# A change to a kernel

A Trainium2 kernel in raw Bass. Each change is traced through the code before it is run; then its result is given, and at the end why.

## The kernel

This version passes the check below. Parts that the changes do not touch are left out, as marked.

~~~python
import concourse.bass as bass
from concourse import mybir
from contextlib import ExitStack
f32 = mybir.dt.float32
f32r = mybir.dt.float32r
i32 = mybir.dt.int32
u32 = mybir.dt.uint32
u8 = mybir.dt.uint8
ALU = mybir.AluOpType
ACT = mybir.ActivationFunctionType
AX = mybir.AxisListType.X
P = 128
SEQ, LEN = 32, 32
TOK = SEQ * LEN
TILES = TOK // P
HALVES = 2
HT = TILES // HALVES
HW = HT * P
BPT = P // LEN
C_EXP, C_PAIRS = 8, 4
C_BLK = C_PAIRS + 1
F_EXP, F_PAIRS = 16, 8
F_BLK = F_PAIRS + 1
F_GROUPS, F_TOPK, F_SCALE = 4, 4, 2.5
HEADS, DH = 16, 64
HB = HEADS // 2
KEYS = LEN + 1
M_EXP, M_FF = 8, 512
M_BLK = M_FF // P
POSN = 2 * LEN - 1
ATT_SCALE = 8.0
MASKED = -1e30
LN_EPS = 1e-5
NORM_EPS = 1e-12
TINY = 2e-38
PAD = 96
C0, F0, Q0 = 0, 2 * C_BLK * P, 2 * C_BLK * P + 2 * F_BLK * P
WCOLS = Q0 + HEADS * DH
V_LNG, V_LNB, V_B1, V_B2, V_GN = 0, 8, 16, 48, 56
V_ROWS = 57
def two_layers(nc, a, out):
    comb_c_dram = nc.dram_tensor("comb_c", [C_EXP, TOK], f32, kind="Internal").ap()
    comb_f_dram = nc.dram_tensor("comb_f", [F_EXP, TOK], f32, kind="Internal").ap()
    gate_m_dram = nc.dram_tensor("gate_m", [M_EXP, TOK], f32, kind="Internal").ap()
    bias_dram = nc.dram_tensor("rel_bias", [HEADS, LEN, LEN], f32, kind="Internal").ap()
    ctx = ExitStack()
    with ctx:
        def sb(name, shape, dt=f32):
            return ctx.enter_context(nc.sbuf_tensor(name, shape, dt))
        def sem(name):
            return ctx.enter_context(nc.semaphore(name))
# ... lines 52 to 65 left out
        base_bias = sb("base_bias", [P, HEADS, LEN])
        v_diag = sb("v_diag", [P, TILES, BPT, DH])
        k_diag = sb("k_diag", [P, SEQ, 2, KEYS])
        ident = sb("ident", [P, P])
        vec_rows = sb("vec_rows", [V_ROWS, P])
        vec = sb("vec", [P, V_ROWS])
        small_rows = sb("small_rows", [SEQ + C_EXP, DH])
        wt_rows = sb("wt_rows", [C_EXP, P])
        wt_T = sb("wt_T", [P, PAD])
        wg_T = sb("wg_T", [P, PAD])
        gk = sb("gk", [P, PAD])
        router_w = sb("router_w", [P, PAD])
        router_b = sb("router_b", [P, M_EXP])
        f_bias = sb("f_bias", [P, F_EXP])
        rp_w1 = sb("rp_w1", [P, P])
        rp_w2 = sb("rp_w2", [P, HEADS])
        rp_b2 = sb("rp_b2", [HEADS, 1])
        rp_T = sb("rp_T", [P, 2, POSN])
        rp_out = sb("rp_out", [HEADS, POSN])
        pos_i = sb("pos_i", [POSN, 1], i32)
        pos = sb("pos", [POSN, 1])
        g_out = sb("g_out", [P, P])
        qk_scale = sb("qk_scale", [P, 2, DH])
        s_dup = sb("s_dup", [P, DH])
        null_b = sb("null_b", [P, HEADS])
        nv_col = sb("nv_col", [P, 1])
        nv_sel = sb("nv_sel", [P, HB, HEADS])
        nv_out = sb("nv_out", [P, P])
        pn_T = sb("pn_T", [P, P])
        mask_u8 = sb("mask_u8", [P, TILES, LEN], u8)
        mask_add = sb("mask_add", [P, TILES, LEN])
        ahead8 = sb("ahead8", [P, 8, 8])
        ahead4 = sb("ahead4", [P, 4, 4])
        iota_i = sb("iota_i", [P, F_EXP], i32)
        iota16 = sb("iota16", [P, F_EXP])
        eps = sb("eps", [P, 1])
        r_z = sb("r_z", [P, TILES, 16])
# ... lines 103 to 120 left out
        rstd = sb("rstd", [P, TILES])
        rp_mv = sb("rp_mv", [POSN, 2, 2])
        rp_st = sb("rp_st", [POSN, 6])
        rp_sd = sb("rp_sd", [POSN, 2])
        n2 = sb("n2", [P, TILES + 1, HEADS])
        rn = sb("rn", [P, TILES + 1, HEADS])
# ... lines 127 to 135 left out
        with nc.sbuf_tensor("arena1", [P, 9216], f32) as arena1:
# ... lines 137 to 143 left out
        early = att_bias[:, :, :, :].rearrange("p t h k -> p (t h k)")
        rp_rows = early[0:POSN, 0:5 * P].rearrange("p (n c) -> p n c", c=P)
        rp_h = early[0:POSN, 5 * P:7 * P].rearrange("p (n c) -> p n c", c=P)
        c_hid = arena1[:, 0:C_BLK * TOK].rearrange("p (b t) -> p b t", t=TOK)
        c_gate = arena1[:, C_BLK * TOK:(C_BLK + C_PAIRS) * TOK].rearrange("p (b t) -> p b t", t=TOK)
# ... lines 149 to 156 left out
        xc_T = arena2[:, 6464:6720].rearrange("p (r c) -> p r c", c=P)
        w2_hi = (w_hi[:, M_EXP * M_FF:WCOLS], w2b_hi[:, :])
        w2_lo = (w_lo[:, M_EXP * M_FF:WCOLS], w2b_lo[:, :])
        f_gate = arena2[:, :].rearrange("p (b t) -> p b t", t=TOK)
        m_gate = arena2[:, :].rearrange("p (b t) -> p b t", t=TOK)
# ... lines 162 to 173 left out
        ps = ctx.enter_context(nc.psum_tensor("ps", [P, 8, 512], f32))
        def bank(n):
            return ps[:, n, :]
        def split_cols(base, blocks, b):
            return lambda w: w[:, base:base + 2 * blocks * P].rearrange(
                "p (g c) -> p g c", g=2)[:, :, b * P:(b + 1) * P]
# ... lines 180 to 182 left out
        CH_F, CH_Q, CH_N = C_BLK, C_BLK + F_BLK, C_BLK + F_BLK + 2
        ld = {n: sem("ld_" + n) for n in (
            "x", "small", "vec", "wc", "wf", "wq", "cd", "fd", "wo", "kv", "gk", "rp", "att", "null",
            "comb_c", "gate_c0", "gate_c1", "comb_f", "gate_f0", "gate_f1", "bias_w", "bias_r", "w1", "w2",
            "gate_mw", "out")}
        m_gate_in = [sem(f"ld_gate_m{e}") for e in range(M_EXP)]
        ready = sem("pool_ready")
        pool_lo = sem("pool_lo")
        pool_mul = sem("pool_mul")
# ... lines 192 to 197 left out
        pool_chain = sem("pool_chain")
# ... lines 199 to 255 left out
        v_var = sem("v_var")
        v_xn = sem("v_xn")
        v_k = sem("v_k")
        v_kv = sem("v_kv")
        v_kd = sem("v_kd")
        v_nv = sem("v_nv")
        v_n2 = sem("v_n2")
        v_red = sem("v_red")
        v_qhat = sem("v_qhat")
        v_bias = sem("v_bias")
        v_max = sem("v_max")
        v_rs = sem("v_rs")
        v_pT = sem("v_pT")
        v_pn = sem("v_pn")
        v_wo = sem("v_wo")
        v_y = sem("v_y")
        v_out = sem("v_out")
        v_chain = sem("v_chain")
        block = ctx.enter_context(nc.Block())
        @block.sync
        def _(sp):
            for s in range(HALVES):
                sp.dma_start(x_tok[:, s * HT:(s + 1) * HT, :],
                             a["x"].rearrange("b s c -> (b s) c").rearrange("(t p) c -> p t c", p=P)
                             [:, s * HT:(s + 1) * HT, :]).then_inc(ld["x"], 16)
            sp.dma_start(wt_rows[:, :], a["L0_cond_wt"]).then_inc(ld["small"], 16)
            sp.dma_start(small_rows[0:SEQ, :], a["cond_64"]).then_inc(ld["small"], 16)
            sp.dma_start(small_rows[SEQ:SEQ + C_EXP, :], a["L0_cond_wg"]).then_inc(ld["small"], 16)
            cview = w_stage[:, C0:C0 + 2 * C_BLK * P].rearrange("p (g c) -> p g c", g=2)
            fview = w_stage[:, F0:F0 + 2 * F_BLK * P].rearrange("p (g c) -> p g c", g=2)
            for view, pre, n, s in ((cview, "L0_cond_", C_PAIRS, "wc"), (fview, "L0_ffn_", F_PAIRS, "wf")):
                for g, name in enumerate(("gate", "up")):
                    sp.dma_start(view[:, g, 0:n * P].rearrange("p (e m) -> p e m", m=DH),
                                 a[pre + "w_" + name].rearrange("e h m -> h e m")).then_inc(ld[s], 16)
                    sp.dma_start(view[:, g, n * P:(n + 1) * P], a[pre + "sw_" + name]).then_inc(ld[s], 16)
            sp.dma_start(c_down[:, 0:C_PAIRS, :], a["L0_cond_w_down"].rearrange("(q e) m c -> (e m) q c", e=2))\
                .then_inc(ld["cd"], 16)
            sp.dma_start(c_down[:, C_PAIRS, :], a["L0_cond_sw_down"]).then_inc(ld["cd"], 16)
            sp.dma_start(w_stage[:, Q0:WCOLS], a["L1_cond_Wq"]).then_inc(ld["wq"], 16)
            sp.dma_start(f_down[:, 0:F_PAIRS, :], a["L0_ffn_w_down"].rearrange("(q e) m c -> (e m) q c", e=2))\
                .then_inc(ld["fd"], 16)
            sp.dma_start(f_down[:, F_PAIRS, :], a["L0_ffn_sw_down"]).then_inc(ld["fd"], 16)
            sp.dma_start(w_kv[:, :], a["L1_cond_Wkv"]).then_inc(ld["kv"], 16)
            sp.dma_start(w_out[:, :, :], a["L1_cond_Wout"].rearrange("(b p) c -> p b c", p=P))\
                .then_inc(ld["wo"], 16)
            sp.wait_ge(v_combT, 1)
            sp.dma_start(comb_c_dram.rearrange("e (t k) -> (e t) k", k=P), comb_T[0:C_EXP * TILES, :])\
                .then_inc(ld["comb_c"], 16)
            sp.wait_ge(ld["comb_c"], 16)
            for s in range(HALVES):
                for e in range(2):
                    sp.dma_start(c_gate[e * DH:(e + 1) * DH, :, s * HW:(s + 1) * HW],
                                 comb_c_dram.rearrange("(q e) k -> e q k", e=2)[e, :, s * HW:(s + 1) * HW]
                                 .partition_broadcast(DH)).then_inc(ld[f"gate_c{s}"], 16)
            sp.wait_ge(v_combT, 2)
            sp.dma_start(comb_f_dram.rearrange("e (t k) -> (e t) k", k=P), comb_T[:, :])\
                .then_inc(ld["comb_f"], 16)
            sp.wait_ge(ld["comb_f"], 16)
            for s in range(HALVES):
                for e in range(2):
                    sp.dma_start(f_gate[e * DH:(e + 1) * DH, :, s * HW:(s + 1) * HW],
                                 comb_f_dram.rearrange("(q e) k -> e q k", e=2)[e, :, s * HW:(s + 1) * HW]
                                 .partition_broadcast(DH)).then_inc(ld[f"gate_f{s}"], 16)
            sp.wait_ge(v_rp, 8)
            row = rp_out[:, 0:LEN]
            skew = bass.AP(row.tensor, row.offset + LEN - 1, [list(row.ap[0]), [-1, LEN], [1, LEN]])
            sp.dma_start(bias_dram, skew).then_inc(ld["bias_w"], 16)
            sp.wait_ge(ld["bias_w"], 16)
            for s in range(BPT):
                sp.dma_start(base_bias[s * LEN:(s + 1) * LEN, :, :], bias_dram.rearrange("h i j -> i h j")).then_inc(ld["bias_r"], 16)
            sp.wait_ge(pool_lo, CH_N)
            sp.wait_ge(act_chunk, CH_N)
            w1_stage = w_stage[:, 0:M_EXP * M_FF].rearrange("p (e f) -> p e f", f=M_FF)
            sp.dma_start(w1_stage, a["L1_ffn_W1"].rearrange("e h f -> h e f")).then_inc(ld["w1"], 16)
            sp.wait_ge(pe_down, 4)
            sp.dma_start(k_tok[:, TILES, :], a["cond_64"][0, :].partition_broadcast(P)).then_inc(ld["null"], 16)
            sp.wait_ge(pool_w1, M_EXP)
            sp.wait_ge(act_w1, M_EXP)
            w2_stage = w_stage[:, 0:M_EXP * M_FF].rearrange("p (e b c) -> p e b c", e=M_EXP, c=P)
            for e in range(M_EXP):
                sp.dma_start(w2_stage[:, e], a["L1_ffn_W2"][e].rearrange("(b p) c -> p b c", p=P))\
                    .then_inc(ld["w2"], 16)
            sp.wait_ge(v_combT, 3)
            sp.dma_start(gate_m_dram.rearrange("e (t k) -> (e t) k", k=P), comb_T[0:M_EXP * TILES, :])\
                .then_inc(ld["gate_mw"], 16)
            sp.wait_ge(ld["gate_mw"], 16)
            for e in range(M_EXP):
                sp.dma_start(m_gate[:, e, :], gate_m_dram[e].partition_broadcast(P)).then_inc(m_gate_in[e], 16)
            for s in range(HALVES):
                sp.wait_ge(v_out, s + 1)
                sp.dma_start(out.rearrange("b s c -> (b s) c").rearrange("(t p) c -> p t c", p=P)
                             [:, s * HT:(s + 1) * HT, :], x_tok[:, s * HT:(s + 1) * HT, :])\
                    .then_inc(ld["out"], 16)
            sp.wait_ge(ld["out"], 32)
        @block.gpsimd
        def _(pool):
            n_chain = [0]
            def link(ins):
                n_chain[0] += 1
                ins.then_inc(pool_chain, 1)
                pool.wait_ge(pool_chain, n_chain[0])
            link(pool.memset(ident[:, :], 0.0))
            pool.affine_select(out=ident[:, :], in_=ident[:, :], compare_op=ALU.not_equal, fill=1.0, base=0,
                               pattern=[[-1, P]], channel_multiplier=1).then_inc(ready, 1)
            pool.memset(g_tok_T, 0.0).then_inc(ready, 1)
            link(pool.memset(gk[:, :], 0.0))
            link(pool.memset(router_w[:, :], 0.0))
            pool.memset(half_neg[:, :], -0.5)
            link(pool.memset(eps_t[:, :], LN_EPS))
            for t, n in ((ahead8, 8), (ahead4, 4)):
                link(pool.memset(t[:, :, :], 0.0))
                pool.affine_select(out=t[:, :, :], in_=t[:, :, :], compare_op=ALU.is_gt, fill=TINY, base=0,
                                   pattern=[[1, n], [-1, n]], channel_multiplier=0).then_inc(ready, 1)
            for t, name, rows in ((0, "L1_ffn_ln_g", 8), (8, "L1_ffn_ln_b", 8), (48, "L1_ffn_b2", 8)):
                pool.dma_start(vec_rows[t:t + rows, :], a[name]).then_inc(ld["vec"], 16)
            pool.dma_start(vec_rows[V_B1:V_B2, :], a["L1_ffn_b1"].rearrange("e (b p) -> (e b) p", p=P))\
                .then_inc(ld["vec"], 16)
            pool.dma_start(vec_rows[V_GN:V_ROWS, :], a["L1_cond_g_norm"].unsqueeze(0)).then_inc(ld["vec"], 16)
            pool.iota(pos_i[:, :], pattern=[[0, 1]], base=LEN - 1, channel_multiplier=-1).then_inc(ready, 1)
            pool.iota(iota_i[:, :], pattern=[[1, F_EXP]], base=0, channel_multiplier=0).then_inc(ready, 1)
            for n, name in enumerate(("w0", "b0", "g0", "b1", "g1")):
                src = a["L1_cond_" + name]
                src = src[0, :] if name == "w0" else src
                pool.dma_start(rp_rows[:, n, :], src.partition_broadcast(POSN)).then_inc(ld["rp"], 16)
            pool.dma_start(rp_w1[:, :], a["L1_cond_w1"]).then_inc(ld["rp"], 16)
            pool.dma_start(rp_w2[:, :], a["L1_cond_w2"]).then_inc(ld["rp"], 16)
            pool.dma_start(rp_b2[:, :], a["L1_cond_b2"].unsqueeze(1)).then_inc(ld["rp"], 16)
            pool.dma_start(gk[:, 0:F_EXP], a["L0_ffn_gate_kernel"]).then_inc(ld["gk"], 16)
            pool.dma_start(f_bias[:, :], a["L0_ffn_gate_bias"].partition_broadcast(P)).then_inc(ld["gk"], 16)
            pool.dma_start(router_w[:, 0:M_EXP], a["L1_ffn_router_W"]).then_inc(ld["gk"], 16)
            pool.dma_start(router_b[:, :], a["L1_ffn_router_b"].partition_broadcast(P)).then_inc(ld["gk"], 16)
            for n, name in enumerate(("q_scale", "k_scale")):
                pool.dma_start(qk_scale[:, n, :], a["L1_cond_" + name].partition_broadcast(P))\
                    .then_inc(ld["att"], 16)
            pool.dma_start(null_b[:, :], a["L1_cond_null_attn_bias"].partition_broadcast(P)).then_inc(ld["att"], 16)
            pool.dma_start(g_out[:, :], a["L1_cond_g_out"].partition_broadcast(P)).then_inc(ld["att"], 16)
            for s in range(BPT):
                pool.dma_start(mask_u8[s * LEN:(s + 1) * LEN, :, :],
                               a["mask_BxS_bf1"].rearrange("(t s) j -> s t j", s=BPT)[s].partition_broadcast(LEN))\
                    .then_inc(ld["att"], 16)
            for h in range(2):
                pool.dma_start(nv_col[h * DH:(h + 1) * DH, :], a["cond_64"][1, :].unsqueeze(1))\
                    .then_inc(ld["att"], 16)
            def split(n):
                pool.wait_ge(act_chunk, n + 1)
                c = chunks[n]
                pool.tensor_tensor(c(w_lo), c(w_stage), c(w_hi).bitcast(f32), ALU.subtract).then_inc(pool_lo, 1)
            for n in range(CH_N):
                split(n)
                if n == C_BLK:
                    pool.memset(k_diag[:, :, :, :], 0.0).then_inc(ready, 1)
                    pool.memset(v_diag[:, :, :, :], 0.0).then_inc(ready, 1)
                    pool.memset(nv_sel[:, :, :], 0.0).then_inc(ready, 1)
                    pool.memset(nv_out[:, :], 0.0).then_inc(ready, 1)
                    pool.memset(pn_T[:, :], 0.0).then_inc(ready, 1)
            for s in range(HALVES):
                pool.wait_ge(ld[f"gate_c{s}"], 32)
                cols = slice(s * HW, (s + 1) * HW)
                for q in (3,):
                    pool.wait_ge(v_hid, C_BLK * s + q + 1)
                    pool.tensor_tensor(c_hid[:, q, cols], c_hid[:, q, cols], c_gate[:, q, cols], ALU.mult)\
                        .then_inc(pool_mul, 1)
            for s in range(HALVES):
                cols = slice(s * HW, (s + 1) * HW)
                pool.wait_ge(ld[f"gate_f{s}"], 32)
                for q in (5, 6, 7):
                    pool.wait_ge(v_hid, 2 * C_BLK + F_BLK * s + q + 1)
                    pool.tensor_tensor(f_hid[:, q, cols], f_hid[:, q, cols], f_gate[:, q, cols], ALU.mult)\
                        .then_inc(pool_mul, 1)
            pool.wait_ge(ld["bias_r"], 16 * BPT)
            for s in range(BPT):
                b = base_bias[s * LEN:(s + 1) * LEN, :, :]
                pool.affine_select(out=b, in_=b, compare_op=ALU.is_ge, fill=MASKED, base=0,
                                   pattern=[[0, HEADS], [-1, LEN]], channel_multiplier=1).then_inc(pool_bias, 1)
                pool.wait_ge(pool_bias, s + 1)
            def rstd_of(n, cols):
                m = cols.stop - cols.start
                link(pool.tensor_tensor(var_e[:, cols], mv[:, cols, 1], eps_t[:, 0:m], ALU.add))
                pool.tensor_tensor(rstd[:, cols], var_e[:, cols], half_neg[:, 0:m], ALU.pow).then_inc(pool_rstd, 1)
            for s in range(HALVES):
                pool.wait_ge(v_var, s + 1)
                rstd_of(s, slice(s * HT, (s + 1) * HT))
            def subtract(t):
                pool.wait_ge(v_max, t + 1)
                pool.tensor_tensor(s_buf[:, t % 2], s_buf[:, t % 2],
                                   smax[:, t % 2, :].unsqueeze(2).broadcast_to([P, HEADS, KEYS]), ALU.subtract)\
                    .then_inc(pool_sub, 1)
            def probs(t):
                pool.wait_ge(v_rs, t + 1)
                if t >= 2:
                    pool.wait_ge(v_pT, t - 1)
                pool.tensor_tensor(p_buf[:, t % 2], e_buf[:, t % 2, :, 0:LEN],
                                   ssum[:, t % 2, :].unsqueeze(2).broadcast_to([P, HEADS, LEN]), ALU.mult)\
                    .then_inc(pool_prob, 1)
            def split_w1(e):
                pool.wait_ge(act_w1, e + 1)
                c = slice(e * M_FF, (e + 1) * M_FF)
                pool.tensor_tensor(w_lo[:, c], w_stage[:, c], w_hi[:, c].bitcast(f32), ALU.subtract)\
                    .then_inc(pool_w1, 1)
            def norms(t):
                pool.wait_ge(v_st, t + 1)
                rstd_of(0, slice(t, t + 1))
                pool.wait_ge(v_st2, t + 1)
                rstd_of(0, slice(t, t + 1))
# ... lines 460 to 470 left out
            def low_input(k):
                pool.wait_ge(act_xe, 2 * (k + 1))
                if k >= 2:
                    pool.wait_ge(pe_m_up, M_BLK * (k - 1))
                pool.tensor_tensor(act_lo[:, (k % 2) * HW:(k % 2 + 1) * HW], x_exp[:, k % 2],
                                   act_hi[:, (k % 2) * HW:(k % 2 + 1) * HW].bitcast(f32), ALU.subtract)\
                    .then_inc(pool_xe, 1)
            def split_w2(e):
                pool.wait_ge(act_w2, e + 1)
                pool.tensor_tensor(w2_lo[e % 2], w_stage[:, e * M_FF:(e + 1) * M_FF], w2_hi[e % 2].bitcast(f32),
                                   ALU.subtract).then_inc(pool_w2, 1)
            low_input(0)
            norms(TILES - 1)
            steps = M_EXP * HALVES
            for k in range(1, steps + 3):
                if k < steps:
                    low_input(k)
                if k % 2 and k // 2 < M_EXP:
                    split_w2(k // 2)
                if k >= 3:
                    j = k - 3
                    pool.wait_ge(v_y, j + 1)
                    if j >= 2:
                        pool.wait_ge(pool_acc, j)
                        pool.tensor_tensor(y_acc[:, j % 2], y_acc[:, j % 2], y_tmp[:, j % 2], ALU.add)\
                            .then_inc(pool_acc, 1)
                    else:
                        pool.tensor_copy(y_acc[:, j % 2], y_tmp[:, j % 2]).then_inc(pool_acc, 1)
        @block.scalar
        def _(act):
            def copy_hi(n):
                act.wait_ge(v_T, n + 1)
                cols = slice(n % 2 * HW, (n % 2 + 1) * HW)
                act.activation(act_hi[:, cols], act_T[:, cols], ACT.Copy).then_inc(act_hi_s, 1)
            def chunk(n):
                act.wait_ge(ld["wc" if n < CH_F else "wf" if n < CH_Q else "wq"], 64 if n < CH_Q else 16)
                act.activation(chunks[n](w_hi), chunks[n](w_stage), ACT.Copy).then_inc(act_chunk, 1)
            chunk(0)
# ... lines 509 to 514 left out
            def gate_copy(u):
                act.wait_ge(pe_up, u + 1)
                if u >= 2:
                    act.wait_ge(v_hid, u - 1)
                act.activation(g_sb[:, u % 2], bank(2 * (u % 2)), ACT.Copy).then_inc(act_g, 1)
            for u in range(2 * C_BLK):
# ... lines 521 to 523 left out
                if u == 5:
                    act.wait_ge(v_rp, 1)
                    act.activation(rp_sd[:, 0:1], rp_mv[:, 0, 1:2], ACT.Sqrt, bias=eps[0:POSN, :])\
                        .then_inc(act_rp, 1)
            chunk(CH_F + 10)
            for s in range(HALVES):
                copy_hi(2 + s)
            act.wait_ge(pe_log, 2)
            act.activation(r_s[:, :, :], bank(4)[:, 0:P].rearrange("p (t e) -> p t e", e=F_EXP), ACT.Sigmoid)\
                .then_inc(act_exp, 1)
            act.wait_ge(v_rp, 2)
            act.activation(rp_h[:, 1, :], rp_h[:, 0, :], ACT.Silu).then_inc(act_rp, 1)
            for u in range(2 * C_BLK, 2 * C_BLK + 2 * F_BLK):
# ... lines 537 to 539 left out
                if u == 2 * C_BLK + 6:
                    act.wait_ge(v_rp, 4)
                    act.activation(rp_sd[:, 1:2], rp_mv[:, 1, 1:2], ACT.Sqrt, bias=eps[0:POSN, :])\
                        .then_inc(act_rp, 1)
                if u == 2 * C_BLK + 8:
# ... lines 545 to 547 left out
            def q_squares(t):
                act.wait_ge(pe_q, t + 1)
                if t >= 2:
                    act.wait_ge(v_red, t - 1)
                act.activation(q_sq[:, t % 2, :], ps[:, 2 * (t % 2):2 * (t % 2) + 2, :].rearrange("p b c -> p (b c)"),
                               ACT.Square).then_inc(act_sq, 1)
                if t == 0:
                    copy_hi(5)
                act.wait_ge(v_red, t + 1)
                act.activation(rn[:, t, :], n2[:, t, :], ACT.Sqrt).then_inc(act_sqrt, 1)
            def q_turned(t):
                act.wait_ge(pe_qT, t + 1)
                act.activation(q_T[:, :, t * P:(t + 1) * P],
                               ps[:, 4 + 2 * (t % 2):6 + 2 * (t % 2), :].rearrange("p b (c k) -> p (b c) k", k=P),
                               ACT.Copy).then_inc(act_qT, 1)
# ... lines 563 to 570 left out
            def att_turned(t):
                act.wait_ge(pe_av, t + 1)
                if t >= 2:
                    act.wait_ge(pe_wo, t - 1)
                act.activation(att_T[:, t % 2].rearrange("p b (s i) -> p b s i", s=BPT),
                               ps[:, 4:6, :].rearrange("p h (s b i) -> p b (h s) i", s=2, b=HB),
                               ACT.Copy).then_inc(act_attT, 1)
            def high_w1(e):
                act.wait_ge(ld["w1"], 16)
                c = slice(e * M_FF, (e + 1) * M_FF)
                act.activation(w_hi[:, c], w_stage[:, c], ACT.Copy).then_inc(act_w1, 1)
            def exps(t):
                act.wait_ge(pool_sub, t + 1)
                if t >= 2:
                    act.wait_ge(pool_prob, t - 1)
                    act.wait_ge(v_pn, t - 1)
                act.activation(e_buf[:, t % 2], s_buf[:, t % 2], ACT.Exp).then_inc(act_pexp, 1)
            def null_turned(t):
                act.wait_ge(pe_pn, t + 1)
                if t >= 1:
                    act.wait_ge(pe_wo, t)
                act.activation(pn_T[0:HEADS, :], bank(7)[0:HEADS, 0:P], ACT.Copy).then_inc(act_pn, 1)
            def out_turned(t):
                act.wait_ge(pe_xcT, t + 1)
                if t >= 2:
                    act.wait_ge(pe_log, 2 + t - 1)
                act.activation(xc_T[:, t % 2, :], bank(7)[:, 0:P], ACT.Copy).then_inc(act_xcT, 1)
                act.activation(act_T[:, t * P:(t + 1) * P], bank(7)[:, P:2 * P], ACT.Copy).then_inc(act_xhT, 1)
            def expert_input(k):
                e, s = divmod(k, HALVES)
                act.wait_ge(act_xhT, TILES if s else HT)
                if k >= 2:
                    act.wait_ge(pool_xe, k - 1)
                act.activation(x_exp[:, k % 2], act_T[:, s * HW:(s + 1) * HW], ACT.Identity,
                               scale=vec[:, V_LNG + e:V_LNG + e + 1], bias=vec[:, V_LNB + e:V_LNB + e + 1])\
                    .then_inc(act_xe, 1)
                if k >= 2:
# ... lines 608 to 623 left out
            def high_w2(e):
                act.wait_ge(ld["w2"], 16 * M_EXP)
                if e >= 2:
                    act.wait_ge(pe_m_down, 2 * (e - 1))
                act.activation(w2_hi[e % 2], w_stage[:, e * M_FF:(e + 1) * M_FF], ACT.Copy).then_inc(act_w2, 1)
            steps = M_EXP * HALVES
            expert_input(1)
            for k in range(steps):
                e = k // HALVES
                if k == 1:
                    act.wait_ge(v_z, 2)
                    act.activation(r_s[:, :, 0:M_EXP], r_z[:, :, 0:M_EXP], ACT.Exp).then_inc(act_exp, 1)
                if k % 2 == 0:
                    high_w2(e)
                for b in range(M_BLK):
                    act.wait_ge(pe_m_up, M_BLK * k + b + 1)
                    if k >= 2:
                        act.wait_ge(v_glo, 2 * (k - 2) + b // 2 + 1)
                    c = V_B1 + e * M_BLK + b
                    act.activation(gelu[:, k % 2, b, :], bank(b), ACT.Gelu, bias=vec[:, c:c + 1])\
                        .then_inc(act_gelu, 1)
                act.wait_ge(act_gelu, M_BLK * (k + 1))
# ... lines 646 to 651 left out
        def _(pe):
            def three(dst, w, x, n=1, first=True, last=True):
                (wh, wl), (xh, xl) = w, x
                pe.matmul(dst, wh, xh, start=first, stop=False)
                pe.matmul(dst, wh, xl, start=False, stop=False)
                return pe.matmul(dst, wl, xh, start=False, stop=last)
            def half_pair(s):
                return act_hi[:, s * HW:(s + 1) * HW], act_lo[:, s * HW:(s + 1) * HW]
            pe.wait_ge(ready, 1)
            pe.wait_ge(ld["small"], 48)
            pe.transpose(bank(7)[:, 0:C_EXP], wt_rows[:, :], ident[0:C_EXP, 0:C_EXP])
# ... lines 663 to 676 left out
            def up_unit(u, base, blocks, s, b, hi_need, lo_need, ch):
                pe.wait_ge(act_hi_s, hi_need)
                pe.wait_ge(v_lo, lo_need)
                pe.wait_ge(pool_lo, ch)
                if u >= 2:
                    pe.wait_ge(act_g, u - 1)
                    pe.wait_ge(v_hid, u - 1)
                for g in range(2):
                    c = slice(base + (g * blocks + b) * P, base + (g * blocks + b + 1) * P)
                    mm = three(bank(2 * (u % 2) + g), (w_hi[:, c], w_lo[:, c]), half_pair(s))
                mm.then_inc(pe_up, 1)
            def turn_gates(n, rows):
                pe.wait_ge(v_comb, n)
                pe.transpose(bank(5)[0:rows, 0:P], comb[:, 0:rows], ident[:, :]).then_inc(pe_comb, 1)
            def rel_turn(n):
                pe.wait_ge(act_rp, 2 * n)
                pe.transpose(bank(7)[:, 256:256 + POSN], rp_h[:, 1, :], ident[0:POSN, 0:POSN]).then_inc(pe_rp, 1)
            for u in range(2 * C_BLK):
                s, b = divmod(u, C_BLK)
                up_unit(u, C0, C_BLK, s, b, s + 1, s + 1, b + 1)
                if u == 5:
                    pe.wait_ge(ld["vec"], 80)
                    pe.transpose(bank(7)[:, 128:128 + V_ROWS], vec_rows[:, :], ident[0:V_ROWS, 0:V_ROWS])\
                        .then_inc(pe_small, 1)
                if u == 6:
                    turn_gates(1, C_EXP * TILES)
            pe.wait_ge(ld["cd"], 32)
            for s in range(HALVES):
                if s == 1:
                    pe.wait_ge(v_small, 4)
                order = (C_PAIRS, 0, 1, 2, 3)
                for n, b in enumerate(order):
                    if b == C_PAIRS:
                        pe.wait_ge(v_hid, C_BLK * (s + 1))
# ... lines 711 to 716 left out
                mm.then_inc(pe_down, 1)
            pe.wait_ge(ld["gk"], 64)
            for t in range(TILES):
                pe.wait_ge(v_T, 2 + t // HT + 1)
                mm = pe.matmul(bank(4)[:, t * F_EXP:t * F_EXP + PAD], act_T[:, t * P:(t + 1) * P], gk[:, :],
                               start=True, stop=True)
            mm.then_inc(pe_log, 1)
            for j in range(2 * F_BLK):
# ... lines 725 to 729 left out
                if j == 3:
                    pe.wait_ge(v_rp, 3)
                    pe.matmul(bank(7)[0:POSN, 320:448], rp_T[:, 0, :], rp_w1[:, :], start=True, stop=True)\
                        .then_inc(pe_rp, 1)
                if j == 9:
# ... lines 735 to 741 left out
            def turn_tiles(s):
                pe.wait_ge(v_xn, s + 1)
                for t in range(HT):
                    mm = pe.transpose(bank(4 + s)[:, t * P:(t + 1) * P], xn_tok[:, s * HT + t, :], ident[:, :])
                mm.then_inc(pe_xT, 1)
# ... lines 747 to 766 left out
            def kv_rows(s):
                pe.wait_ge(ld["kv"], 16)
                pe.wait_ge(v_T, 4 + s + 1)
                for t in range(HT):
                    cols = slice((s * HT + t) * P, (s * HT + t + 1) * P)
                    mm = pe.matmul(bank(6 + s)[:, t * P:(t + 1) * P], act_T[:, cols], w_kv[:, :],
                                   start=True, stop=True)
                mm.then_inc(pe_kv, 1)
# ... lines 775 to 787 left out
            def q_turn(t):
                pe.wait_ge(v_qhat, t + 1)
                if t == 0:
                    pe.wait_ge(v_T, 5)
                if t == 1:
                    pe.wait_ge(v_kv, 1)
                if t >= 2:
                    pe.wait_ge(act_qT, t - 1)
                for b in range(HB):
                    mm = pe.transpose(bank(4 + 2 * (t % 2) + b // 4)[:, (b % 4) * P:(b % 4 + 1) * P],
                                      q_hat[:, t % 2, b * P:(b + 1) * P], ident[:, :])
                mm.then_inc(pe_qT, 1)
# ... lines 800 to 816 left out
            def scores(t):
                pe.wait_ge(act_qT, TILES)
                if t >= 2:
                    pe.wait_ge(v_max, t - 1)
                pe.wait_ge(v_kd, 1)
                for b in range(HB):
                    for s in range(BPT):
                        mm = pe.matmul(ps[s * LEN:(s + 1) * LEN, 2 * (t % 2) + b // 4,
                                          (b % 4) * 2 * KEYS:(b % 4 + 1) * 2 * KEYS],
                                       q_T[:, b, t * P + s * LEN:t * P + (s + 1) * LEN],
                                       k_diag[:, t * BPT + s].rearrange("p u k -> p (u k)"), start=True, stop=True)
                mm.then_inc(pe_sim, 1)
            def null_turn(t):
                pe.wait_ge(v_pn, t + 1)
                if t >= 2:
                    pe.wait_ge(act_xhT, t - 1)
                pe.transpose(bank(7)[0:HEADS, 0:P], p_null[:, t % 2, :], ident[:, :]).then_inc(pe_pn, 1)
            def out_turn(t):
                pe.wait_ge(act_pn, min(t + 2, TILES))
                pe.wait_ge(v_xc, t + 1)
                pe.transpose(bank(7)[:, 0:P], xc[:, t, :], ident[:, :])
                pe.wait_ge(v_xh, t + 1)
                pe.transpose(bank(7)[:, P:2 * P], xh_tok[:, t % 2, :], ident[:, :]).then_inc(pe_xcT, 1)
            def route(t):
                pe.wait_ge(act_xhT, t + 1)
                pe.wait_ge(act_pn, min(t + 3, TILES))
                pe.matmul(bank(7)[:, 256 + t * M_EXP:256 + t * M_EXP + PAD], xc_T[:, t % 2, :], router_w[:, :],
                          start=True, stop=True).then_inc(pe_log, 1)
            def values(t):
                pe.wait_ge(v_pT, t + 1)
                if t >= 1:
                    pe.wait_ge(act_attT, t)
                for s in range(BPT):
                    for h in range(2):
                        mm = pe.matmul(ps[h * DH:(h + 1) * DH, 4 + s // 2,
                                          (s % 2) * HB * LEN:(s % 2 + 1) * HB * LEN],
                                       v_diag[:, t, s, :],
                                       pT_buf[:, t % 2].rearrange("p (b u) i -> p u b i", u=2)[:, h],
                                       start=True, stop=True)
                mm.then_inc(pe_av, 1)
            def project(t):
                pe.wait_ge(act_attT, t + 1)
                pe.wait_ge(act_pn, t + 1)
                if t >= 1:
                    pe.wait_ge(v_wo, t)
                for b in range(HB):
                    pe.matmul(bank(6)[:, 0:P], att_T[:, t % 2, b, :], w_out[:, b, :], start=(b == 0), stop=False)
                pe.matmul(bank(6)[:, 0:P], pn_T[:, :], nv_out[:, :], start=False, stop=True).then_inc(pe_wo, 1)
# ... lines 865 to 876 left out
            def m_up(k):
                e = k // HALVES
                pe.wait_ge(pool_xe, k + 1)
                r = k % 2
                x = act_hi[:, r * HW:(r + 1) * HW], act_lo[:, r * HW:(r + 1) * HW]
                for b in range(M_BLK):
                    if k >= 1:
                        pe.wait_ge(act_gelu, M_BLK * (k - 1) + b + 1)
                    if k == 0:
                        pe.wait_ge(v_max, TILES)
                    c = slice(e * M_FF + b * P, e * M_FF + (b + 1) * P)
                    three(bank(b), (w_hi[:, c], w_lo[:, c]), x).then_inc(pe_m_up, 1)
# ... lines 889 to 922 left out
        def _(dve):
            n_chain = [0]
            def link(ins):
                n_chain[0] += 1
                ins.then_inc(v_chain, 1)
                dve.wait_ge(v_chain, n_chain[0])
            def turned(s, src, base, scale=None, lo=True):
                cols = slice(s * HW, (s + 1) * HW)
                if scale is None:
                    dve.tensor_copy(act_T[:, cols], src).then_inc(v_T, 1)
                else:
                    dve.tensor_scalar(act_T[:, cols], src, scale, None, ALU.mult).then_inc(v_T, 1)
                if lo:
                    dve.wait_ge(v_T, base + s + 1)
                    dve.wait_ge(act_hi_s, base + s + 1)
                    dve.tensor_tensor(act_lo[:, cols], act_T[:, cols], act_hi[:, cols].bitcast(f32), ALU.subtract)\
                        .then_inc(v_lo, 1)
# ... lines 940 to 942 left out
            dve.wait_ge(pe_small, 1)
            dve.wait_ge(ready, 2)
            dve.tensor_copy(wt_T[:, 0:C_EXP], bank(7)[:, 0:C_EXP]).then_inc(v_small, 1)
            dve.tensor_copy(g_tok_T[0:DH, :].rearrange("p (b i) -> p b i", i=LEN),
# ... lines 947 to 952 left out
            def c_unit(u):
                s, b = divmod(u, C_BLK)
                dve.wait_ge(act_g, u + 1)
                if u >= 2:
                    dve.wait_ge(v_hid, u - 1)
                link(dve.scalar_tensor_tensor(g_lk[:, u % 2], g_sb[:, u % 2], 0.01, g_sb[:, u % 2], ALU.mult, ALU.max))
                dve.tensor_tensor(c_hid[:, b, s * HW:(s + 1) * HW], g_lk[:, u % 2], bank(2 * (u % 2) + 1), ALU.mult)\
                    .then_inc(v_hid, 1)
            z, e8 = r_z[:, :, 0:8], r_s[:, :, 0:8]
            def bc(x, n=8):
                return x.unsqueeze(2).broadcast_to([P, TILES, n])
            def rank8(v):
                big = r_big[:, :].rearrange("p (t e f) -> p t e f", e=8, f=8)
                link(dve.tensor_tensor(big, v.unsqueeze(2).broadcast_to([P, TILES, 8, 8]),
                                       v.unsqueeze(3).broadcast_to([P, TILES, 8, 8]), ALU.subtract))
                link(dve.tensor_tensor(big, big, ahead8[:, :, :].unsqueeze(1).broadcast_to([P, TILES, 8, 8]),
                                       ALU.is_ge))
                link(dve.tensor_reduce(r_rank[:, :, 0:8], big, AX, ALU.add))
# ... lines 971 to 979 left out
            c_unit(1)
            dve.wait_ge(ready, 6)
            rank8(e8)
            c_unit(2)
# ... lines 984 to 990 left out
            def rp_norm(n, sig):
                dve.wait_ge(act_rp, sig)
                link(dve.reciprocal(rp_sd[:, n:n + 1], rp_sd[:, n:n + 1]))
                link(dve.tensor_scalar(rp_h[:, 0, :], rp_h[:, 0, :], rp_mv[:, n, 0:1], rp_sd[:, n:n + 1],
                                       ALU.subtract, ALU.mult))
                dve.tensor_tensor(rp_h[:, 0, :], rp_h[:, 0, :], rp_rows[:, 2 + 2 * n, :], ALU.mult).then_inc(v_rp, 1)
            dve.wait_ge(ld["rp"], 128)
            dve.tensor_copy(iota16[:, :], iota_i[:, :])
            link(dve.tensor_copy(pos[:, :], pos_i[:, :]))
# ... lines 1000 to 1006 left out
            dve.wait_ge(pe_small, 2)
            dve.tensor_copy(vec[:, :], bank(7)[:, 128:128 + V_ROWS]).then_inc(v_small, 1)
            dve.wait_ge(pe_comb, 1)
            dve.tensor_copy(comb_T[0:64, :], bank(5)[0:64, 0:P]).then_inc(v_combT, 1)
# ... lines 1011 to 1024 left out
            def f_unit(u):
                s, b = divmod(u, F_BLK)
                n = 2 * C_BLK + u
                dve.wait_ge(act_g, n + 1)
                dve.tensor_tensor(f_hid[:, b, s * HW:(s + 1) * HW], g_sb[:, n % 2], bank(2 * (n % 2) + 1), ALU.mult)\
                    .then_inc(v_hid, 1)
            f_unit(0)
            f_unit(1)
            dve.wait_ge(act_exp, 2)
            dve.wait_ge(ld["gk"], 64)
            link(dve.tensor_tensor(r_s[:, :, :], r_s[:, :, :], f_bias[:, :].unsqueeze(1).broadcast_to([P, TILES, 16]),
                                   ALU.add))
# ... lines 1037 to 1048 left out
            dve.wait_ge(pe_rp, 1)
            dve.tensor_copy(rp_T[:, 0, :], bank(7)[:, 256:256 + POSN]).then_inc(v_rp, 1)
            big4 = r_big[:, 0:P].rearrange("p (t e f) -> p t e f", e=4, f=4)
            link(dve.tensor_tensor(big4, ma.unsqueeze(2).broadcast_to([P, TILES, 4, 4]),
# ... lines 1053 to 1086 left out
            for u in range(8, 16):
                f_unit(u)
                if u == 10:
                    dve.wait_ge(pe_rp, 3)
                    dve.tensor_copy(rp_T[:, 1, :], bank(7)[:, 256:256 + POSN]).then_inc(v_rp, 1)
                if u == 13:
                    dve.wait_ge(pe_rp, 4)
# ... lines 1094 to 1107 left out
            def norm_stats(s):
                dve.wait_ge(pe_down, 2 + s + 1)
                xs = x_tok[:, s * HT:(s + 1) * HT, :].rearrange("p t c -> p (t c)")
                link(dve.tensor_tensor(xs, xs, bank(6 + s), ALU.add))
                for t in range(HT):
                    ins = dve.bn_stats(st6[:, s, t, :], x_tok[:, s * HT + t, :])
                link(ins)
                for t in range(HT):
                    ins = dve.bn_aggr(mv[:, s * HT + t, :], st6[:, s, t, :])
                ins.then_inc(v_var, 1)
            def normed(s):
                dve.wait_ge(pool_rstd, s + 1)
                for t in range(s * HT, (s + 1) * HT):
                    ins = dve.tensor_scalar(xn_tok[:, t, :], x_tok[:, t, :], mv[:, t, 0:1], rstd[:, t:t + 1],
                                            ALU.subtract, ALU.mult)
                ins.then_inc(v_xn, 1)
            dve.wait_ge(ld["att"], 160)
            dve.wait_ge(ready, 11)
            for h in range(2):
                rows = slice(h * DH, (h + 1) * DH)
# ... lines 1128 to 1135 left out
            normed(0)
            dve.wait_ge(pool_bias, BPT)
            def biases(tiles):
                for t in tiles:
                    ins = dve.tensor_tensor(att_bias[:, t, :, 0:LEN], base_bias[:, :, :],
                                            mask_add[:, t, :].unsqueeze(1).broadcast_to([P, HEADS, LEN]), ALU.add)
                ins.then_inc(v_bias, 1)
# ... lines 1143 to 1152 left out
            def keys_and_values(s):
                dve.wait_ge(pe_kv, s + 1)
                kv = bank(6 + s).rearrange("p (t c) -> p t c", c=P)
                dve.tensor_copy(k_tok[:, s * HT:(s + 1) * HT, :], kv[:, :, 0:DH])
                for q in range(BPT):
                    rows = slice(q * LEN, (q + 1) * LEN)
                    ins = dve.tensor_copy(v_diag[rows, s * HT:(s + 1) * HT, q, :], kv[rows, :, DH:P])
                if s == 1:
                    ins.then_inc(v_kv, 1)
# ... lines 1162 to 1203 left out
            def scored(t):
                dve.wait_ge(pe_sim, t + 1)
                if t >= 2:
                    dve.wait_ge(act_pexp, t - 1)
                if t == 0:
                    dve.wait_ge(pe_qT, TILES)
                link(dve.tensor_tensor(s_buf[:, t % 2].rearrange("p (g h) k -> p g (h k)", g=2),
                                       ps[:, 2 * (t % 2):2 * (t % 2) + 2, 0:8 * KEYS],
                                       att_bias[:, t].rearrange("p (g h) k -> p g (h k)", g=2), ALU.add))
                dve.tensor_reduce(smax[:, t % 2, :], s_buf[:, t % 2], AX, ALU.max).then_inc(v_max, 1)
            def summed(t):
                dve.wait_ge(act_pexp, t + 1)
                if t >= 2:
                    dve.wait_ge(pool_prob, t - 1)
                link(dve.tensor_reduce(ssum[:, t % 2, :], e_buf[:, t % 2], AX, ALU.add))
                dve.reciprocal(ssum[:, t % 2, :], ssum[:, t % 2, :]).then_inc(v_rs, 1)
                dve.wait_ge(v_rs, t + 1)
                if t >= 2:
                    dve.wait_ge(pe_pn, t - 1)
                dve.tensor_tensor(p_null[:, t % 2, :], e_buf[:, t % 2, :, LEN], ssum[:, t % 2, :], ALU.mult)\
                    .then_inc(v_pn, 1)
            def turned_probs(t):
                dve.wait_ge(pool_prob, t + 1)
                if t >= 2:
                    dve.wait_ge(pe_av, t - 1)
                dve.transpose(pT_buf[:, t % 2].rearrange("p h k -> p (h k)"),
                              p_buf[:, t % 2].rearrange("p h k -> p (h k)")).then_inc(v_pT, 1)
            def projected(t):
                dve.wait_ge(pe_wo, t + 1)
                link(dve.bn_stats(st6[:, 0, 0, :], bank(6)[:, 0:P]))
                dve.bn_aggr(mv[:, t, :], st6[:, 0, 0, :]).then_inc(v_st, 1)
            def att_normed(t):
                dve.wait_ge(pool_rstd, 2 + 2 * t + 1)
                dve.tensor_scalar(xc[:, t, :], bank(6)[:, 0:P], mv[:, t, 0:1], rstd[:, t:t + 1],
                                  ALU.subtract, ALU.mult).then_inc(v_wo, 1)
                dve.wait_ge(v_wo, t + 1)
                dve.tensor_tensor(xc[:, t, :], xc[:, t, :], g_out[:, :], ALU.mult).then_inc(v_xc, 1)
                dve.wait_ge(v_xc, t + 1)
                link(dve.bn_stats(st6[:, 0, 1, :], xc[:, t, :]))
                dve.bn_aggr(mv[:, t, :], st6[:, 0, 1, :]).then_inc(v_st2, 1)
            def input_normed(t):
                dve.wait_ge(pool_rstd, 2 + 2 * t + 2)
                if t >= 2:
                    dve.wait_ge(pe_xcT, t - 1)
                dve.tensor_scalar(xh_tok[:, t % 2, :], xc[:, t, :], mv[:, t, 0:1], rstd[:, t:t + 1],
                                  ALU.subtract, ALU.mult).then_inc(v_xh, 1)
# ... lines 1250 to 1270 left out
            def split_gelu(k, half):
                b = slice(2 * half, 2 * half + 2)
                dve.wait_ge(act_gelu, M_BLK * k + 2 * half + 2)
                if k >= 2:
                    dve.wait_ge(pe_m_down, k - 1)
                if half == 0:
                    dve.tensor_copy(g_hi[:, k % 2, b, :], gelu[:, k % 2, b, :]).then_inc(v_ghi, 1)
                    dve.wait_ge(v_ghi, k + 1)
                else:
                    dve.wait_ge(act_ghi, k + 1)
                dve.tensor_tensor(g_lo[:, k % 2, b, :], gelu[:, k % 2, b, :], g_hi[:, k % 2, b, :].bitcast(f32),
                                  ALU.subtract).then_inc(v_glo, 1)
# ... lines 1283 to 1320 left out
_INS = ['x', 'cond_64', 'mask_BxS_bf1', 'L0_cond_wt', 'L0_cond_wg', 'L0_cond_w_gate', 'L0_cond_w_up',
# ... lines 1322 to 1327 left out
def kernel(**inputs):
# ... lines 1329 to 1334 left out
    for name in _INS:
# ... lines 1336 to 1339 left out
        views[name] = nc.dram_tensor(f"in_{name}", v.shape, _mybir.dt.from_np(v.dtype), kind="ExternalInput").ap()
    out = nc.dram_tensor("out_0", (SEQ, LEN, P), f32, kind="ExternalOutput").ap()
# ... lines 1342 to 1345 left out
~~~

## The check

Each version is built for the chip and then run in the instruction-level simulator with its race detector on. The run must end, and the outputs must be finite and agree with the reference within bounds. A version can fail by a data race, a semaphore race, a deadlock, NaN or inf, wrong values, a read of memory that it has not written, or a refusal by the build. The simulator fills memory that was never written with NaN and refuses most reads of bytes that still belong to an earlier tile. The race detector takes semaphore waits and drains, with what follows from them, as order. Queue order serves between TensorE's matmuls and transposes, except in the row-tile case below; on another engine it does not order a compute instruction's write after an earlier compute instruction's read, whatever the distance. It also counts as data races, when nothing orders them, two engines on one PSUM bank and 32-partition quadrant, reads included; two matmuls from different row tiles of one tiling mode into one bank and quadrant; and two Pool instructions in which different Q7 cores both read or both write the same 16 partitions, the cores being counted from each operand's start partition. A wait on an engine's compute instruction covers its earlier compute instructions. Most reads of SBUF or PSUM bytes last written under another tensor's name are refused, padding included.

## Change 1, to the kernel above

~~~diff
--- before.py
+++ after.py
@@ -298,6 +298,34 @@
             sp.dma_start(w_kv[:, :], a["L1_cond_Wkv"]).then_inc(ld["kv"], 16)
             sp.dma_start(w_out[:, :, :], a["L1_cond_Wout"].rearrange("(b p) c -> p b c", p=P))\
                 .then_inc(ld["wo"], 16)
+            for t, name, rows in ((0, "L1_ffn_ln_g", 8), (8, "L1_ffn_ln_b", 8), (48, "L1_ffn_b2", 8)):
+                sp.dma_start(vec_rows[t:t + rows, :], a[name]).then_inc(ld["vec"], 16)
+            sp.dma_start(vec_rows[V_B1:V_B2, :], a["L1_ffn_b1"].rearrange("e (b p) -> (e b) p", p=P))\
+                .then_inc(ld["vec"], 16)
+            sp.dma_start(vec_rows[V_GN:V_ROWS, :], a["L1_cond_g_norm"].unsqueeze(0)).then_inc(ld["vec"], 16)
+            for n, name in enumerate(("w0", "b0", "g0", "b1", "g1")):
+                src = a["L1_cond_" + name]
+                src = src[0, :] if name == "w0" else src
+                sp.dma_start(rp_rows[:, n, :], src.partition_broadcast(POSN)).then_inc(ld["rp"], 16)
+            sp.dma_start(rp_w1[:, :], a["L1_cond_w1"]).then_inc(ld["rp"], 16)
+            sp.dma_start(rp_w2[:, :], a["L1_cond_w2"]).then_inc(ld["rp"], 16)
+            sp.dma_start(rp_b2[:, :], a["L1_cond_b2"].unsqueeze(1)).then_inc(ld["rp"], 16)
+            sp.dma_start(gk[:, 0:F_EXP], a["L0_ffn_gate_kernel"]).then_inc(ld["gk"], 16)
+            sp.dma_start(f_bias[:, :], a["L0_ffn_gate_bias"].partition_broadcast(P)).then_inc(ld["gk"], 16)
+            sp.dma_start(router_w[:, 0:M_EXP], a["L1_ffn_router_W"]).then_inc(ld["gk"], 16)
+            sp.dma_start(router_b[:, :], a["L1_ffn_router_b"].partition_broadcast(P)).then_inc(ld["gk"], 16)
+            for n, name in enumerate(("q_scale", "k_scale")):
+                sp.dma_start(qk_scale[:, n, :], a["L1_cond_" + name].partition_broadcast(P))\
+                    .then_inc(ld["att"], 16)
+            sp.dma_start(null_b[:, :], a["L1_cond_null_attn_bias"].partition_broadcast(P)).then_inc(ld["att"], 16)
+            sp.dma_start(g_out[:, :], a["L1_cond_g_out"].partition_broadcast(P)).then_inc(ld["att"], 16)
+            for s in range(BPT):
+                sp.dma_start(mask_u8[s * LEN:(s + 1) * LEN, :, :],
+                               a["mask_BxS_bf1"].rearrange("(t s) j -> s t j", s=BPT)[s].partition_broadcast(LEN))\
+                    .then_inc(ld["att"], 16)
+            for h in range(2):
+                sp.dma_start(nv_col[h * DH:(h + 1) * DH, :], a["cond_64"][1, :].unsqueeze(1))\
+                    .then_inc(ld["att"], 16)
             sp.wait_ge(v_combT, 1)
             sp.dma_start(comb_c_dram.rearrange("e (t k) -> (e t) k", k=P), comb_T[0:C_EXP * TILES, :])\
                 .then_inc(ld["comb_c"], 16)
@@ -366,36 +394,8 @@
                 link(pool.memset(t[:, :, :], 0.0))
                 pool.affine_select(out=t[:, :, :], in_=t[:, :, :], compare_op=ALU.is_gt, fill=TINY, base=0,
                                    pattern=[[1, n], [-1, n]], channel_multiplier=0).then_inc(ready, 1)
-            for t, name, rows in ((0, "L1_ffn_ln_g", 8), (8, "L1_ffn_ln_b", 8), (48, "L1_ffn_b2", 8)):
-                pool.dma_start(vec_rows[t:t + rows, :], a[name]).then_inc(ld["vec"], 16)
-            pool.dma_start(vec_rows[V_B1:V_B2, :], a["L1_ffn_b1"].rearrange("e (b p) -> (e b) p", p=P))\
-                .then_inc(ld["vec"], 16)
-            pool.dma_start(vec_rows[V_GN:V_ROWS, :], a["L1_cond_g_norm"].unsqueeze(0)).then_inc(ld["vec"], 16)
             pool.iota(pos_i[:, :], pattern=[[0, 1]], base=LEN - 1, channel_multiplier=-1).then_inc(ready, 1)
             pool.iota(iota_i[:, :], pattern=[[1, F_EXP]], base=0, channel_multiplier=0).then_inc(ready, 1)
-            for n, name in enumerate(("w0", "b0", "g0", "b1", "g1")):
-                src = a["L1_cond_" + name]
-                src = src[0, :] if name == "w0" else src
-                pool.dma_start(rp_rows[:, n, :], src.partition_broadcast(POSN)).then_inc(ld["rp"], 16)
-            pool.dma_start(rp_w1[:, :], a["L1_cond_w1"]).then_inc(ld["rp"], 16)
-            pool.dma_start(rp_w2[:, :], a["L1_cond_w2"]).then_inc(ld["rp"], 16)
-            pool.dma_start(rp_b2[:, :], a["L1_cond_b2"].unsqueeze(1)).then_inc(ld["rp"], 16)
-            pool.dma_start(gk[:, 0:F_EXP], a["L0_ffn_gate_kernel"]).then_inc(ld["gk"], 16)
-            pool.dma_start(f_bias[:, :], a["L0_ffn_gate_bias"].partition_broadcast(P)).then_inc(ld["gk"], 16)
-            pool.dma_start(router_w[:, 0:M_EXP], a["L1_ffn_router_W"]).then_inc(ld["gk"], 16)
-            pool.dma_start(router_b[:, :], a["L1_ffn_router_b"].partition_broadcast(P)).then_inc(ld["gk"], 16)
-            for n, name in enumerate(("q_scale", "k_scale")):
-                pool.dma_start(qk_scale[:, n, :], a["L1_cond_" + name].partition_broadcast(P))\
-                    .then_inc(ld["att"], 16)
-            pool.dma_start(null_b[:, :], a["L1_cond_null_attn_bias"].partition_broadcast(P)).then_inc(ld["att"], 16)
-            pool.dma_start(g_out[:, :], a["L1_cond_g_out"].partition_broadcast(P)).then_inc(ld["att"], 16)
-            for s in range(BPT):
-                pool.dma_start(mask_u8[s * LEN:(s + 1) * LEN, :, :],
-                               a["mask_BxS_bf1"].rearrange("(t s) j -> s t j", s=BPT)[s].partition_broadcast(LEN))\
-                    .then_inc(ld["att"], 16)
-            for h in range(2):
-                pool.dma_start(nv_col[h * DH:(h + 1) * DH, :], a["cond_64"][1, :].unsqueeze(1))\
-                    .then_inc(ld["att"], 16)
             def split(n):
                 pool.wait_ge(act_chunk, n + 1)
                 c = chunks[n]
~~~

### Trace

1. Hunks, in order.
 - Hunk 1 adds to the `sync` body, after the `w_out` load and before `sp.wait_ge(v_combT, 1)`, loads into `vec_rows`, `rp_rows`, `rp_w1`, `rp_w2`, `rp_b2`, `gk`, `f_bias`, `router_w`, `router_b`, `qk_scale`, `null_b`, `g_out`, `mask_u8`, `nv_col`, with increments on `ld["vec"]`, `ld["rp"]`, `ld["gk"]`, `ld["att"]`.
 - Hunk 2 removes the same loads from the `gpsimd` body. The memsets, the `affine_select`s and both `iota`s stay there. No PSUM bank, shape or pool tag changes.

2. Counts on the moved semaphores.
 - `ld["vec"]`: three loads from the loop, one for `L1_ffn_b1`, one for `L1_cond_g_norm`; 5 x 16 = 80, and PE waits `pe.wait_ge(ld["vec"], 80)`.
 - `ld["rp"]`: five rows plus `rp_w1`, `rp_w2`, `rp_b2`; 8 x 16 = 128, and DVE waits 128.
 - `ld["gk"]`: `gk`, `f_bias`, `router_w`, `router_b`; 4 x 16 = 64, and PE and DVE wait 64.
 - `ld["att"]`: 2 for `qk_scale`, 1 `null_b`, 1 `g_out`, 4 masks, 2 `nv_col`; 10 x 16 = 160, and DVE waits 160.
 Each printed wait asks for the full total, so no partial mix of increments satisfies it, and every increment now comes from one issuing engine. No semaphore race comes from these.

3. Legality of the new issuer. The moved loads are plain copies with equal dtypes as far as printed: `mask_u8` is `u8`, the rest `f32`. None transposes, accumulates or indexes indirectly. The Trainium skill's page on DMA ties casting and accumulation to the GpSimd path and allows plain copies from SP. The source dtype of `mask_BxS_bf1` is set in left-out lines of `kernel`, so a cast there cannot be excluded or shown. The largest element-wise pattern here is `nv_col`, 64 elements, far from the 65,535-descriptor limit. Nothing printed refuses the build.

4. Could the new SP position create a deadlock? The added loads stand before the first SP wait, `sp.wait_ge(v_combT, 1)`. The SP instructions before them are only `dma_start`s with no `wait_ge`: two for `x`, three small, eight for `wc`/`wf`, two `cd`, one `wq`, two `fd`, one `kv`, one `wo`, which is 20. All moved loads are issued without waiting on any engine, so a waiter on `ld["vec"]` or `ld["gk"]` gets its increments. No cycle is formed.

5. Which order did the removed block carry? The Pool body reads
 `link(pool.memset(gk[:, :], 0.0))`
 `link(pool.memset(router_w[:, :], 0.0))`
 and `link` does `ins.then_inc(pool_chain, 1)` followed by `pool.wait_ge(pool_chain, n_chain[0])`. First trip: the `ident` memset takes the chain to 1. Second: `gk` takes it to 2 and Pool waits for 2. Third: `router_w` takes it to 3 and Pool waits for 3. The `eps_t`, `ahead8` and `ahead4` memsets take it to 4, 5 and 6. In the version before, `pool.dma_start(gk[:, 0:F_EXP], ...)` and `pool.dma_start(router_w[:, 0:M_EXP], ...)` came after those waits on Pool, so both zero fills had completed before their loads were issued.

6. Is that order kept on SP for `gk`? The two writers are now:
 - Pool: `pool.memset(gk[:, :], 0.0)`, columns 0 to 95 on 128 partitions, 384 bytes each.
 - SP: `sp.dma_start(gk[:, 0:F_EXP], a["L0_ffn_gate_kernel"])`, columns 0 to 15, 64 bytes per partition.
 They overlap on columns 0 to 15 of all 128 partitions. By step 4 SP has executed no wait before this load. It is issued after 20 loads plus 5 for `vec`, 8 for `rp`, so it is the 33rd, but position in SP's queue says nothing about Pool's progress. SP never waits on `pool_chain` in the printed body, and its first waits that could imply Pool progress come later. Conversely, Pool has no wait on any `ld` semaphore before the memset, so the memset is not ordered after the load either. The two writes are unordered in both directions.

7. Same question for `router_w`. The memset writes columns 0 to 95, and `sp.dma_start(router_w[:, 0:M_EXP], ...)` writes columns 0 to 7. The same absence of waits applies: 32 bytes on each of 128 partitions are written by two parties with no order. If the memset landed late, the loaded weights would be zeroed; whether it does so in time is a matter of schedule, but the unordered pair exists on every schedule.

8. Do the readers become unordered too? PE reads `gk[:, :]` in the `pe_log` matmuls, 96 columns including the zero pad 16 to 95, after `pe.wait_ge(ld["gk"], 64)`. That wait no longer implies the memset. However `up_unit` earlier ran `pe.wait_ge(pool_lo, ch)`, and the increments on `pool_lo` come from Pool `split(n)` instructions after the memset; a wait on an engine's compute instruction covers its earlier compute instructions. The pad read is therefore ordered after the memset. The same wait covers `route(t)` reading `router_w`. The reads are closed; the write pair of steps 6 and 7 precedes them.

9. The other moved destinations. `vec_rows`, `rp_w1`, `rp_w2`, `rp_b2`, `f_bias`, `router_b`, `qk_scale`, `null_b`, `g_out`, `mask_u8` and `nv_col` have no printed writer other than the load. `nv_col` feeds `nv_sel`/`nv_out`, whose Pool memsets hit different tensors. `rp_rows` lives in `early`, a view of `att_bias`; one printed writer there, `biases`, comes on DVE after its wait `dve.wait_ge(ld["rp"], 128)`. Some other `att_bias` writers are in left-out lines. These tensors show no fresh hazard.

10. What stays on Pool. `pos_i` and `iota_i` keep their `ready` increments, and the order of `ready` increments is unchanged: `ident`, `g_tok_T`, two masks, two iotas, then five memsets, 11 in all, as `dve.wait_ge(ready, 11)` asks. No wait was lost with the removed lines except the order by position described in step 5.

11. Weighing. Counts, legality and progress hold. The one fault is that the zero fills of `gk` and `router_w` on Pool and the loads into their first columns from SP are concurrent writes without any semaphore between them. It is certain on every schedule for a detector that takes waits as order, whereas wrong values would need the memset to land late. The forecast is a data race on `gk`, with `router_w` as the second instance.

Verdict before the run: it fails with a data race (chance of passing: 3 in 100).

### Result

The version failed with a data race.

~~~text
RaceCondition: Single-core race (core 0)
WRITE(gk) without proper synchronization with prior op WRITE(gk) which is Pool instruction #9, but this WRITE is only synchronized with Pool instructions through #4. The current op is SDMA packets on HWDGE queue of SP (qSPDynamicHW) engines 0,1,2,3,4,5,6,7,8,9,10,11,12,13,14,15 (#33 on engine 0).
Prior Instruction I-159 :  PL Memset out=[dt.float32@gk_set:[[96, 128], [1, 96]]] mode=Const constant=0  update:S[pool_chain]++1
Current Instruction I-85 :  SP DMACopy out=[dt.float32@gk_set:[[96, 128], [1, 16]]] in=[dt.float32@in_L0_ffn_gate_kernel_set:[[16, 128], [1, 16]]] queue=qSPDynamicHW mode=Copy oob_is_err=True cce_op=AluOpType.bypass single_packet=False ant_dge_precooked=True  update:S[ld_gk]+=16
~~~

## Trying a fix

Steps 5 to 7 found this: I-159, Pool #9, is the `gk` memset; I-85, `#33 on engine 0`, is SP's load, synchronized with Pool only through #4. SP needs `pool_chain` at 3, which covers `gk` and `router_w`.

~~~diff
--- before.py
+++ after.py
@@ -311,4 +311,5 @@
             sp.dma_start(rp_w2[:, :], a["L1_cond_w2"]).then_inc(ld["rp"], 16)
             sp.dma_start(rp_b2[:, :], a["L1_cond_b2"].unsqueeze(1)).then_inc(ld["rp"], 16)
+            sp.wait_ge(pool_chain, 3)
             sp.dma_start(gk[:, 0:F_EXP], a["L0_ffn_gate_kernel"]).then_inc(ld["gk"], 16)
             sp.dma_start(f_bias[:, :], a["L0_ffn_gate_bias"].partition_broadcast(P)).then_inc(ld["gk"], 16)
~~~

The wait puts both zero fills before both loads. Pool reaches count 3 without waiting on SP or any load, so no deadlock follows. Count 4 is issued after Pool itself waits for 3, so it races with no counted increment. The iotas remain covered by `dve.wait_ge(ready, 6)`. The remaining risk is a second fault in left-out lines, likely around `att_bias`, which the first race hid. Chance of passing: 92 in 100.

The patched version passed the check.

The run confirms that the patched version passes the check; it was not run on a chip. The one wait cures the fault for `gk` and, being placed before both loads, for `router_w`. No run tested `router_w` alone. SP now holds the `gk` load and everything behind it until Pool reaches the count. The forecast's `att_bias` risk was a guess at left-out lines; no such fault showed.

## Why change 1 failed

The checker takes semaphore waits and drains as order, and a place in SP's queue gives none against Pool. Before the change both parties sat on Pool, where `link` made Pool wait for each fill before it issued the load.

A chip could be harmed: the Trainium skill's architecture page says that engines run in parallel and synchronize only through semaphores, so a late memset would zero loaded gate weights. That outcome was not run.

The trace in hindsight. The forecast was right. Step 6 decided it, resting on step 5's finding that the Pool-side `link` wait had held the order.

One false number, in step 6: "it is the 33rd". By its own sum 20 + 5 + 8 = 33 loads stand before it, so the `gk` load is the 34th; the message's `#33 on engine 0` is a separate count whose base is not printed. The finding does not depend on this.

Step 7 named `router_w` as a second instance; the message does not name it, and the patched version orders it with the same wait. Step 9's remark that `nv_col` feeds `nv_sel`/`nv_out` rested on left-out lines. The pass of the patched version settles, for the check, step 3's doubt about a refused cast, and bears out step 4's finding on progress.

To carry over. When a load moves to another engine's queue, look for every access to the same buffer, here a zero fill, that the old place ordered before the load, and check that the load in its new place still comes after it, by a wait of its own or through other waits.
